# Edge path: one-hot segment masks built on the Scalar engine from a negated slot table instead of on the Vector engine

A Trainium2 kernel in raw Bass, reviewed for correctness before it was run.

## The reference

~~~python
import numpy as np
import jax
import jax.numpy as jnp
def _softmax(x, axis=-1):
    return jax.nn.softmax(x, axis=axis)
def _gelu(x):
    return jax.nn.gelu(x, approximate=True)
def _silu(x):
    return jax.nn.silu(x)
def _sigmoid(x):
    return jax.nn.sigmoid(x)
def _layernorm(x, axis=-1, eps=1e-05):
    m = jnp.mean(x, axis=axis, keepdims=True)
    v = jnp.var(x, axis=axis, keepdims=True)
    return (x - m) / jnp.sqrt(v + eps)
def _scatter_add(tgt, idx, src, axis=0):
    return tgt.at[idx].add(src)
def _segment_sum(src, seg, n):
    return jax.ops.segment_sum(src, seg, n)
kernel_name = 'mk_gnn_preln_d1_gnn_r8_3109e3'
def setup_inputs(seed: int=0):
    np.random.seed(seed)
    _w = jnp.asarray
    def _rec_inputs():
        import jax
        import jax.numpy as jnp
        _gk = jax.random.key(seed)
        x = -0.0003713 + 1 * jax.random.normal(jax.random.fold_in(_gk, 1), (6250, 256), jnp.float32)
        _s = jax.random.randint(jax.random.fold_in(_gk, 2), (100000,), 0, 6250, jnp.int32)
        _d = jax.random.randint(jax.random.fold_in(_gk, 3), (100000,), 0, 6250, jnp.int32)
        _loop = jnp.arange(6250, dtype=jnp.int32)
        src = jnp.concatenate([_s, _d, _loop])
        dst = jnp.concatenate([_d, _s, _loop])
        _o = jnp.argsort(dst, stable=True)
        src = src[_o]
        dst = dst[_o]
        edge_attr_65 = 0.000166551 + 1.00014 * jax.random.normal(jax.random.fold_in(_gk, 11), (206250, 65), jnp.float32)
        return (x, src, dst, edge_attr_65)
    x, src, dst, edge_attr_65 = _rec_inputs()
    def _L0_gnn_setup():
        import jax, jax.numpy as jnp
        import numpy as np
        N_NODES = 6250
        N_EDGES = 100000
        D = 256
        F_EDGE = 64
        LN_EPS = 1e-05
        key = jax.random.key(seed)
        ks = jax.random.split(key, 12)
        s = 0.05
        return {'x': jax.random.normal(ks[0], (N_NODES, D), jnp.float32), 'edge_index': jax.random.randint(ks[1], (2, N_EDGES), 0, N_NODES, jnp.int64), 'edge_attr': jax.random.normal(ks[2], (N_EDGES, F_EDGE + 1), jnp.float32), 'W_e1': jax.random.normal(ks[3], (D, F_EDGE), jnp.float32) * s, 'b_e1': jnp.zeros((D,), jnp.float32), 'W_e2': jax.random.normal(ks[4], (D, D), jnp.float32) * s, 'b_e2': jnp.zeros((D,), jnp.float32), 'W_le': jax.random.normal(ks[5], (D, D), jnp.float32) * s, 'b_le': jnp.zeros((D,), jnp.float32), 'W_g1': jax.random.normal(ks[6], (D, D), jnp.float32) * s, 'b_g1': jnp.zeros((D,), jnp.float32), 'ln_g': jnp.ones((D,), jnp.float32), 'ln_b': jnp.zeros((D,), jnp.float32), 'W_g2': jax.random.normal(ks[7], (D, D), jnp.float32) * s, 'b_g2': jnp.zeros((D,), jnp.float32)}
    _L0_gnn_all = _L0_gnn_setup()
    _L0_gnn_in = {k: v for k, v in _L0_gnn_all.items() if k in ('W_e1', 'b_e1', 'W_e2', 'b_e2', 'W_le', 'b_le', 'W_g1', 'b_g1', 'ln_g', 'ln_b', 'W_g2', 'b_g2')}
    del _L0_gnn_all
    return {'x': x, 'src': src, 'dst': dst, 'edge_attr_65': edge_attr_65, 'L0_gnn_W_e1': _L0_gnn_in['W_e1'], 'L0_gnn_b_e1': _L0_gnn_in['b_e1'], 'L0_gnn_W_e2': _L0_gnn_in['W_e2'], 'L0_gnn_b_e2': _L0_gnn_in['b_e2'], 'L0_gnn_W_le': _L0_gnn_in['W_le'], 'L0_gnn_b_le': _L0_gnn_in['b_le'], 'L0_gnn_W_g1': _L0_gnn_in['W_g1'], 'L0_gnn_b_g1': _L0_gnn_in['b_g1'], 'L0_gnn_ln_g': _L0_gnn_in['ln_g'], 'L0_gnn_ln_b': _L0_gnn_in['ln_b'], 'L0_gnn_W_g2': _L0_gnn_in['W_g2'], 'L0_gnn_b_g2': _L0_gnn_in['b_g2']}
def reference(x, src, dst, edge_attr_65, L0_gnn_W_e1, L0_gnn_b_e1, L0_gnn_W_e2, L0_gnn_b_e2, L0_gnn_W_le, L0_gnn_b_le, L0_gnn_W_g1, L0_gnn_b_g1, L0_gnn_ln_g, L0_gnn_ln_b, L0_gnn_W_g2, L0_gnn_b_g2):
    import jax
    import jax.numpy as jnp
    def _L0_gnn_ref(x, edge_index, edge_attr, W_e1, b_e1, W_e2, b_e2, W_le, b_le, W_g1, b_g1, ln_g, ln_b, W_g2, b_g2):
        import jax, jax.numpy as jnp
        import numpy as np
        N_NODES = 6250
        N_EDGES = 100000
        D = 256
        F_EDGE = 64
        LN_EPS = 1e-05
        polarity = jnp.clip(edge_attr[:, 0:1], 0.0, 1.0)
        raw = edge_attr[:, 1:]
        e = jax.nn.relu(raw @ W_e1.T + b_e1) @ W_e2.T + b_e2
        gated = e * (polarity + 0.01)
        edge_emb = gated @ W_le.T + b_le
        src, dst = (edge_index[0], edge_index[1])
        msg = jax.nn.relu(x[src] + edge_emb)
        aggr = jax.ops.segment_sum(msg, dst, num_segments=x.shape[0])
        h = (x + aggr) @ W_g1.T + b_g1
        mu = jnp.mean(h, axis=-1, keepdims=True)
        var = jnp.mean(jnp.square(h - mu), axis=-1, keepdims=True)
        hn = (h - mu) * jax.lax.rsqrt(var + LN_EPS) * ln_g + ln_b
        return jax.nn.relu(hn) @ W_g2.T + b_g2
    edge_index = jnp.stack([src, dst])
    h = jnp.maximum(_layernorm(x, axis=-1), 0.0)
    x = x + _L0_gnn_ref(h, edge_index, edge_attr_65, L0_gnn_W_e1, L0_gnn_b_e1, L0_gnn_W_e2, L0_gnn_b_e2, L0_gnn_W_le, L0_gnn_b_le, L0_gnn_W_g1, L0_gnn_b_g1, L0_gnn_ln_g, L0_gnn_ln_b, L0_gnn_W_g2, L0_gnn_b_g2)
    return x
_drawn_inputs = setup_inputs
def setup_inputs(seed=0):
    import zlib
    import numpy as np
    out = dict(_drawn_inputs(seed))
    spreads = {'L0_gnn_b_e1': (0.0, 2.0),
     'L0_gnn_b_e2': (0.0, 0.445),
     'L0_gnn_b_le': (0.0, 0.1),
     'L0_gnn_b_g1': (0.0, 2.0),
     'L0_gnn_ln_g': (1.0, 0.2),
     'L0_gnn_ln_b': (0.0, 0.1),
     'L0_gnn_b_g2': (0.0, 0.1)}
    factors = {'edge_attr_65': 4.079, 'L0_gnn_W_e1': 4.893}
    for name, (base, spread) in spreads.items():
        noise = np.random.default_rng([zlib.crc32(name.encode()), seed]).standard_normal(out[name].shape)
        drawn = base * np.exp(spread * noise) if base else spread * noise
        out[name] = jnp.asarray(drawn.astype(out[name].dtype))
    for name, factor in factors.items():
        out[name] = (out[name] * factor).astype(out[name].dtype)
    return out
~~~

## The kernel before

This version passed the check below.

Parts that the change does not touch are left out, as marked.

~~~python
import concourse.bass as bass
from concourse import mybir
from contextlib import ExitStack
F32 = mybir.dt.float32
F32R = mybir.dt.float32r
I32 = mybir.dt.int32
ALU = mybir.AluOpType
ACT = mybir.ActivationFunctionType
AX = mybir.AxisListType
N = 6250
E = 206250
D = 256
F = 64
EPS = 1e-05
P = 128
NT = 49
NP = NT * P
LAST = N - (NT - 1) * P
ST = 125
NS = E // ST
TILES = (E + P - 1) // P
FULL = E // P
TAIL = E - FULL * P
UNITS = TILES // 4
GU = 4
GROUPS = (UNITS + GU - 1) // GU
GE = GU * 4 * P
TOP = NP - P
NR = 3
NX = 4
NODE_GROUPS = [(4 * g, min(4, NT - 4 * g)) for g in range((NT + 3) // 4)]
X_CHUNKS = [(7 * c, 7) for c in range(6)] + [(42, 6)]
def gnn(nc, x, src, dst, src_m, dst_m, pol_m, pol, first, attrT, W_e1T, b_e1, b_e1r, W_e2, b_e2, W_leT, b_le,
        W_g1T, b_g1, ln_g, ln_b, W_g2T, b_g2, out):
    ctx = ExitStack()
    with ctx:
        tables = nc.dram_tensor("gather_table", [NP, D], F32, kind="Internal").ap()
        aggd = nc.dram_tensor("aggregate_table", [NP + P, D], F32, kind="Internal").ap()
        def sb(name, shape, dt=F32, c=ctx):
            return c.enter_context(nc.sbuf_tensor(name, shape, dt))
        def sem(name, c=ctx):
            return c.enter_context(nc.semaphore(name))
        bank = [ctx.enter_context(nc.psum_tensor(f"bank{i}", [P, 512], F32)) for i in range(8)]
        ident = sb("ident", [P, P])
        ones = sb("ones", [P, P])
        iota_i = sb("iota_i", [P, P], I32)
        iota = sb("iota", [P, P])
        aggT = sb("aggT", [P, 2, NP])
        w1 = sb("w1", [P, D])
# ... lines 50 to 55 left out
        sidx = sb("sidx", [P, TILES], I32)
        slot = sb("slot", [P, TILES])
        gt = sb("gt", [P, TILES])
        base = sb("base", [P, GROUPS])
# ... lines 60 to 77 left out
        def setup():
            with ExitStack() as c:
# ... lines 80 to 93 left out
                loads = [
                    (w1[0:F, :], W_e1T), (w1[F:P, :], W_e1T),
                    (btmp[64:65, :], b_e1r[None, :]), (btmp[96:97, :], b_e1r[None, :]),
                    (b1[:, :], b_e1),
                    (we2[:, :, :], W_e2.rearrange("(k p) n -> p k n", p=P)),
                    (be2[:, :], b_e2),
                    (wle[:, :, :], W_leT.rearrange("(k p) n -> p k n", p=P)),
                    (ble[:, :], b_le[None, :].broadcast_to([P, D])),
                    (wg1[:, :, :], W_g1T.rearrange("(k p) n -> p k n", p=P)),
                    (bg1[:, :], b_g1[None, :]),
                    (lng[:, :], ln_g),
                    (lnb[:, :], ln_b),
                    (wg2[:, :, :], W_g2T.rearrange("(k p) n -> p k n", p=P)),
                    (bg2[:, :], b_g2[None, :].broadcast_to([P, D])),
                ]
                edges = [
                    (dst_i[:, 0:FULL], dst_m), (dst_i[0:TAIL, FULL:TILES], dst[FULL * P:E][:, None]),
                    (sidx[:, 0:FULL], src_m), (sidx[0:TAIL, FULL:TILES], src[FULL * P:E][:, None]),
                    (gt[:, 0:FULL], pol_m), (gt[0:TAIL, FULL:TILES], pol[FULL * P:E][:, None]),
                    (first_i[:, :], first[None, :].broadcast_to([P, GROUPS])),
                ]
                @block.sync
# ... lines 116 to 124 left out
                def _(eng):
                    eng.memset(dst_i[:, FULL:TILES], 0).then_inc(s_z, 1)
                    eng.memset(sidx[:, FULL:TILES], 0).then_inc(s_z, 1)
                    eng.memset(gt[:, FULL:TILES], 0.0).then_inc(s_z, 1)
                    eng.memset(ident[:, :], 0.0).then_inc(s_m, 1)
                    eng.memset(ones[:, :], 1.0)
                    eng.memset(onr[:, :].bitcast(F32), 1.0)
                    eng.memset(c2r[:, :].bitcast(F32), 0.0)
                    eng.memset(w1r[:, 1, :].bitcast(F32), 0.0).then_inc(s_m, 1)
                    eng.iota(iota_i[:, :], pattern=[[1, P]], base=0, channel_multiplier=0).then_inc(s_io, 1)
                    eng.wait_ge(s_m, 1)
                    eng.affine_select(out=ident[:, :], in_=ident[:, :], compare_op=ALU.not_equal, fill=1.0,
                                      base=0, pattern=[[-1, P]], channel_multiplier=1)
                @block.tensor
                def _(eng):
                    eng.wait_ge(s_w, 16 * len(loads))
                    for k in range(2):
                        for m in range(2):
                            eng.matmul(bank[0][:, D * k:D * k + D], we2[:, m, P * k:P * k + P], wle[:, m, :],
                                       start=(m == 0), stop=(m == 1))
                    for m in range(2):
                        last = eng.matmul(bank[1][0:1, 0:D], be2[:, m:m + 1], wle[:, m, :],
                                          start=(m == 0), stop=(m == 1))
                    last.then_inc(s_c, 1)
                    eng.wait_ge(s_bad, 1)
                    eng.wait_ge(s_m, 2)
                    eng.matmul(bank[2][0:1, 0:1], bad[:, 0:1], ones[:, 0:1], start=True, stop=True).then_inc(s_f, 1)
                @block.vector
                def _(eng):
                    n = [0]
                    def link(ins):
                        n[0] += 1
                        ins.then_inc(s_v, 1)
                        eng.wait_ge(s_v, n[0])
                    eng.wait_ge(s_io, 1)
                    eng.tensor_copy(iota[:, :], iota_i[:, :])
                    eng.memset(low2[:, :], 0.0)
                    eng.wait_ge(s_i, 16 * len(edges))
                    eng.tensor_copy(base[:, :], first_i[:, :])
                    eng.tensor_copy(slot[:, :], dst_i[:, :])
                    link(eng.tensor_scalar(gt[:, :], gt[:, :], 0.0, 1.0, ALU.max, ALU.min))
                    link(eng.tensor_scalar(gt[:, :], gt[:, :], 0.01, None, ALU.add))
                    link(eng.tensor_scalar(base[:, :], base[:, :], float(TOP), None, ALU.min))
                    eng.tensor_copy(base_i[:, :], base[0:1, :])
                    w = 4 * GU
                    m = FULL // w
                    sv = slot[:, 0:m * w].rearrange("p (g k) -> p g k", k=w)
                    bv = base[:, 0:m].rearrange("p (g k) -> p g k", k=1).broadcast_to([P, m, w])
                    eng.tensor_tensor(sv, sv, bv, ALU.subtract)
                    link(eng.tensor_scalar(slot[:, m * w:TILES], slot[:, m * w:TILES], base[:, m:m + 1], None, ALU.subtract))
                    eng.tensor_reduce(low2[:, 0:1], slot[:, 0:FULL], axis=AX.X, op=ALU.max)
                    eng.tensor_reduce(low2[:, 1:2], slot[:, 0:FULL], axis=AX.X, op=ALU.min)
                    eng.tensor_copy(low2[0:TAIL, 2:3], slot[0:TAIL, FULL:TILES])
                    link(eng.tensor_copy(low2[0:TAIL, 3:4], slot[0:TAIL, FULL:TILES]))
                    link(eng.tensor_scalar(low2[:, 0:4:2], low2[:, 0:4:2], float(P - 1), None, ALU.is_gt))
                    link(eng.tensor_scalar(low2[:, 1:4:2], low2[:, 1:4:2], 0.0, None, ALU.is_lt))
                    eng.tensor_reduce(bad[:, 0:1], low2[:, :], axis=AX.X, op=ALU.max).then_inc(s_bad, 1)
                    eng.wait_ge(s_c, 1)
                    eng.wait_ge(s_m, 2)
                    link(eng.tensor_copy(wc[:, :, :], bank[0][:, :].rearrange("p (k n) -> p k n", k=2)))
                    link(eng.tensor_copy(c2[:, :], bank[1][0:1, 0:D]))
                    eng.tensor_copy(c2r[0:1, :], c2[:, :])
                    eng.tensor_copy(wcr[:, 0, :, :], wc[:, :, :])
                    eng.tensor_copy(w1r[:, 0, :], w1[:, :])
                    link(eng.tensor_copy(btmr[64:65, :], btmp[64:65, :]))
                    link(eng.tensor_copy(btmr[96:97, :], btmp[96:97, :]))
                    eng.tensor_tensor(c2r[32:33, :], c2[:, :], c2r[0:1, :].bitcast(F32), ALU.subtract)
                    eng.tensor_tensor(wcr[:, 1, :, :], wc[:, :, :], wcr[:, 0, :, :].bitcast(F32), ALU.subtract)
                    eng.tensor_tensor(w1r[0:F, 1, :], w1[0:F, :], w1r[0:F, 0, :].bitcast(F32), ALU.subtract)
                    eng.tensor_copy(w1r[64:65, 1, :], btmp[64:65, :])
                    eng.tensor_tensor(w1r[96:97, 1, :], btmp[96:97, :], btmr[96:97, :].bitcast(F32), ALU.subtract)
                    eng.wait_ge(s_f, 1)
                    eng.tensor_copy(flag_i[:, :], bank[2][0:1, 0:1])
        def node_prelude(tag):
            with ExitStack() as c:
                x_sb = sb(f"x_sb{tag}", [P, NT, D], F32, c)
                xn = sb(f"xn{tag}", [P, 2, 4, D], F32, c)
                h = sb(f"h{tag}", [P, 2, 4, D], F32, c)
                hb = sb(f"hb{tag}", [P, 2, 4, D], F32, c)
                s_z = sem(f"s_z{tag}", c)
                s_x = [sem(f"s_x{tag}_{i}", c) for i in range(len(X_CHUNKS) + 1)]
                s_st = sem(f"s_st{tag}", c)
                s_ag = sem(f"s_ag{tag}", c)
                s_sq = sem(f"s_sq{tag}", c)
                s_rs = sem(f"s_rs{tag}", c)
                s_n = sem(f"s_n{tag}", c)
                s_h = sem(f"s_h{tag}", c)
                s_hb = sem(f"s_hb{tag}", c)
                s_o = [sem(f"s_o{tag}_{i}", c) for i in range(2)]
                s_t = sem(f"s_t{tag}", c)
                s_e = sem(f"s_e{tag}", c)
                block = c.enter_context(nc.Block())
                @block.sync
                def _(eng):
                    for i, (t, n) in enumerate(X_CHUNKS):
                        eng.dma_start(x_sb[:, t:t + n, :],
                                      x[t * P:(t + n) * P, :].rearrange("(t p) d -> p t d", p=P)).then_inc(s_x[i], 16)
                    eng.wait_ge(s_z, 1)
                    eng.dma_start(x_sb[0:LAST, NT - 1, :], x[(NT - 1) * P:N, :]).then_inc(s_x[-1], 16)
                    for g, (t, n) in enumerate(NODE_GROUPS):
                        eng.wait_ge(s_hb, g + 1)
                        eng.dma_start(tables[t * P:(t + n) * P, :].rearrange("(t p) d -> p t d", p=P),
                                      hb[:, g % 2, 0:n, :]).then_inc(s_o[g % 2], 16)
                    for i in range(2):
                        eng.wait_ge(s_o[i], 16 * len(range(i, len(NODE_GROUPS), 2)))
                @block.vector
                def _(eng):
                    eng.memset(x_sb[96:P, NT - 1, :], 0.0).then_inc(s_z, 1)
                    for i, (t, n) in enumerate(X_CHUNKS + [(NT - 1, 1)]):
                        eng.wait_ge(s_x[i], 16)
                        for k in range(t, t + n):
                            last = eng.bn_stats(st[:, k, :], x_sb[:, k, :])
                    last.then_inc(s_st, 1)
                    eng.wait_ge(s_st, 1)
                    for k in range(NT):
                        last = eng.bn_aggr(mv[:, k, :], st[:, k, :])
                    last.then_inc(s_ag, 1)
                    eng.wait_ge(s_ag, 1)
                    eng.tensor_scalar(rs[:, :], mv[:, :, 1], EPS, None, ALU.add).then_inc(s_ag, 1)
                    eng.wait_ge(s_sq, 1)
                    eng.reciprocal(rs[:, :], rs[:, :]).then_inc(s_rs, 1)
                    eng.wait_ge(s_rs, 1)
                    for g, (t, n) in enumerate(NODE_GROUPS):
                        if g >= 2:
                            eng.wait_ge(s_h, g - 1)
                        for k in range(n):
                            last = eng.tensor_scalar(xn[:, g % 2, k, :], x_sb[:, t + k, :], mv[:, t + k, 0:1],
                                                     rs[:, t + k:t + k + 1], ALU.subtract, ALU.mult)
                        last.then_inc(s_n, 1)
                def evacuate(eng, g):
                    t, n = NODE_GROUPS[g]
                    eng.wait_ge(s_t, g + 1)
                    for k in range(2):
                        last = eng.copy(aggT[:, k, t * P:(t + n) * P], bank[2 * (g % 2) + k][:, 0:n * P])
                    last.then_inc(s_e, 1)
                @block.scalar
                def _(eng):
                    eng.wait_ge(s_ag, 2)
                    eng.activation(rs[:, :], rs[:, :], ACT.Sqrt).then_inc(s_sq, 1)
                    for g, (t, n) in enumerate(NODE_GROUPS):
                        eng.wait_ge(s_n, g + 1)
                        if g >= 2:
                            eng.wait_ge(s_hb, g - 1)
                            eng.wait_ge(s_t, g - 1)
                        eng.activation(h[:, g % 2, 0:n, :], xn[:, g % 2, 0:n, :], ACT.Relu).then_inc(s_h, 1)
                        if g >= 1:
                            evacuate(eng, g - 1)
                    evacuate(eng, len(NODE_GROUPS) - 1)
                @block.gpsimd
                def _(eng):
                    for g, (t, n) in enumerate(NODE_GROUPS):
                        eng.wait_ge(s_h, g + 1)
                        if g >= 2:
                            eng.wait_ge(s_o[g % 2], 16 * (g // 2))
                        for k in range(n):
                            last = eng.tensor_tensor(hb[:, g % 2, k, :], h[:, g % 2, k, :], ble[:, :], ALU.add)
                        last.then_inc(s_hb, 1)
                @block.tensor
                def _(eng):
                    for g, (t, n) in enumerate(NODE_GROUPS):
                        eng.wait_ge(s_h, g + 1)
                        if g >= 2:
                            eng.wait_ge(s_e, g - 1)
                        for j in range(n):
                            for k in range(2):
                                last = eng.transpose(bank[2 * (g % 2) + k][:, j * P:j * P + P],
                                                     h[:, g % 2, j, k * P:k * P + P], ident[:, :])
                        last.then_inc(s_t, 1)
        def edge_path():
            with ExitStack() as c:
                raw = sb("raw", [F, NR, 1024], F32, c)
                m1 = sb("m1", [P, 2, 512], F32R, c)
                m2 = sb("m2", [P, 2, 512], F32R, c)
                hh = sb("hh", [P, 2, 2, 512], F32R, c)
                hl = sb("hl", [P, 2, 2, 512], F32R, c)
                hx = sb("hx", [P, NX, 4, D], F32, c)
                mh = sb("mh", [P, 2, 4, D], F32R, c)
                ml = sb("ml", [P, 2, 4, D], F32R, c)
                oh = sb("oh", [P, 2, 4, P], F32R, c)
                agw = sb("agw", [P, 2, D], F32, c)
                r_load = [sem(f"r_load{i}", c) for i in range(NR)]
                r_hx = [sem(f"r_hx{i}", c) for i in range(NX)]
                r_m2 = sem("r_m2", c)
                r_rh = sem("r_rh", c)
                r_rl = sem("r_rl", c)
                r_l1 = sem("r_l1", c)
                r_hh = sem("r_hh", c)
                r_hl = sem("r_hl", c)
                r_l2 = sem("r_l2", c)
                r_t = sem("r_t", c)
                r_mh = sem("r_mh", c)
                r_ml = sem("r_ml", c)
                r_oh = sem("r_oh", c)
                r_sg = sem("r_sg", c)
                r_ev = sem("r_ev", c)
                r_tr = sem("r_tr", c)
                r_ad = sem("r_ad", c)
                LA = [bank[0], bank[1]]
                LB = [bank[2], bank[3], bank[4], bank[5]]
                SG = [bank[6], bank[7]]
                block = c.enter_context(nc.Block())
                @block.sync
                def _(eng):
                    for n in range((UNITS + 1) // 2):
                        if n >= NR:
                            eng.wait_ge(r_rh, 2 * (n - NR) + 2)
                            eng.wait_ge(r_rl, 2 * (n - NR) + 2)
                        w = min(1024, E - 1024 * n)
                        eng.dma_start(raw[:, n % NR, 0:w], attrT[1:1 + F, 1024 * n:1024 * n + w]).then_inc(r_load[n % NR], 16)
                @block.gpsimd
                def _(eng):
                    for u in range(UNITS):
                        if u >= NX:
                            eng.wait_ge(r_t, 2 * (u - NX) + 2)
                        for j in range(4):
                            t = 4 * u + j
                            eng.indirect_dma_start(out=hx[:, u % NX, j, :], out_offset=None, in_=tables,
                                                   in_offset=bass.IndirectOffsetOnAxis(ap=sidx[:, t:t + 1], axis=0)
                                                   ).then_inc(r_hx[u % NX], 16)
                def part(u):
                    return raw[:, (u // 2) % NR, 512 * (u % 2):512 * (u % 2) + 512]
                def loaded(eng, u):
                    eng.wait_ge(r_load[(u // 2) % NR], 16 * ((u // 2) // NR + 1))
                @block.scalar
                def _(eng):
                    def raw_high(u):
                        loaded(eng, u)
                        if u >= 2:
                            eng.wait_ge(r_l1, 2 * (u - 2) + 2)
                        eng.copy(m1[0:F, u % 2, :], part(u))
                        eng.copy(m2[0:F, u % 2, :], part(u)).then_inc(r_rh, 1)
                    def hidden_high(u):
                        if u >= 2:
                            eng.wait_ge(r_l2, 2 * (u - 2) + 2)
                        for k in range(2):
                            eng.wait_ge(r_l1, 2 * u + k + 1)
                            eng.activation(hh[:, u % 2, k, :], LA[k][:, :], ACT.Relu).then_inc(r_hh, 1)
                    def message_high(u):
                        if u >= 2:
                            eng.wait_ge(r_sg, u - 1)
                        for q in range(2):
                            eng.wait_ge(r_t, 2 * u + q + 1)
                            eng.activation(mh[:, u % 2, 2 * q:2 * q + 2, :],
                                           LB[(2 * u + q) % 4][:, :].rearrange("p (j n) -> p j n", j=2),
                                           ACT.Relu).then_inc(r_mh, 1)
                    def window_out(g):
                        eng.wait_ge(r_sg, min(GU * g + GU, UNITS))
                        if g >= 2:
                            eng.wait_ge(r_tr, g - 1)
                        eng.copy(agw[:, g % 2, :], SG[g % 2][:, 0:D]).then_inc(r_ev, 1)
                    raw_high(0)
                    raw_high(1)
                    hidden_high(0)
                    for u in range(UNITS):
                        if u + 1 < UNITS:
                            hidden_high(u + 1)
                        if u + 2 < UNITS:
                            raw_high(u + 2)
                        message_high(u)
                        if u % GU == 0 and u >= GU:
                            window_out(u // GU - 1)
                    window_out(GROUPS - 1)
                @block.vector
                def _(eng):
                    def raw_low(u):
                        loaded(eng, u)
                        eng.wait_ge(r_rh, u + 1)
                        eng.tensor_tensor(m1[F:P, u % 2, :], part(u), m1[0:F, u % 2, :].bitcast(F32),
                                          ALU.subtract).then_inc(r_rl, 1)
                    def hidden_low(u):
                        if u >= 2:
                            eng.wait_ge(r_l2, 2 * (u - 2) + 2)
                        for k in range(2):
                            eng.wait_ge(r_hh, 2 * u + k + 1)
                            eng.scalar_tensor_tensor(out=hl[:, u % 2, k, :], in0=LA[k][:, :], scalar=0.0,
                                                     in1=hh[:, u % 2, k, :].bitcast(F32),
                                                     op0=ALU.max, op1=ALU.subtract).then_inc(r_hl, 1)
                    def onehot(u):
                        if u >= 2:
                            eng.wait_ge(r_sg, u - 1)
                        for j in range(4):
                            t = 4 * u + j
                            last = eng.tensor_scalar(oh[:, u % 2, j, :], iota[:, :], slot[:, t:t + 1], None, ALU.is_equal)
                        last.then_inc(r_oh, 1)
                    def total(u):
                        eng.wait_ge(r_hx[u % NX], 64 * (u // NX + 1))
                        for q in range(2):
                            eng.wait_ge(r_l2, 2 * u + q + 1)
                            for j in range(2):
                                t = 4 * u + 2 * q + j
                                b = LB[(2 * u + q) % 4][:, D * j:D * j + D]
                                last = eng.scalar_tensor_tensor(out=b, in0=b, scalar=gt[:, t:t + 1],
                                                                in1=hx[:, u % NX, 2 * q + j, :],
                                                                op0=ALU.mult, op1=ALU.add)
                            last.then_inc(r_t, 1)
                    def message_low(u):
                        if u >= 2:
                            eng.wait_ge(r_sg, u - 1)
                        for q in range(2):
                            eng.wait_ge(r_mh, 2 * u + q + 1)
                            eng.scalar_tensor_tensor(out=ml[:, u % 2, 2 * q:2 * q + 2, :].rearrange("p j n -> p (j n)"),
                                                     in0=LB[(2 * u + q) % 4][:, :], scalar=0.0,
                                                     in1=mh[:, u % 2, 2 * q:2 * q + 2, :].rearrange("p j n -> p (j n)").bitcast(F32),
                                                     op0=ALU.max, op1=ALU.subtract).then_inc(r_ml, 1)
                    def window_add(g):
                        b0 = eng.value_load(base_i[0:1, g:g + 1], min_val=0, max_val=TOP)
                        eng.wait_ge(r_tr, g + 1)
                        if g >= 1:
                            eng.wait_ge(r_ad, g)
                        to = aggT[:, :, bass.ds(b0, P)]
                        eng.tensor_tensor(to, to, SG[g % 2][:, 0:2 * P].rearrange("p (k n) -> p k n", k=2),
                                          ALU.add).then_inc(r_ad, 1)
                    eng.memset(m2[64:P, :, :].bitcast(F32), 0.0).then_inc(r_m2, 1)
                    eng.wait_ge(r_m2, 1)
                    eng.memset(m2[64:65, :, :].bitcast(F32), 1.0)
                    eng.memset(m2[96:97, :, :].bitcast(F32), 1.0).then_inc(r_m2, 1)
                    raw_low(0)
                    raw_low(1)
                    hidden_low(0)
                    for u in range(UNITS):
                        if u + 1 < UNITS:
                            hidden_low(u + 1)
                        if u + 2 < UNITS:
                            raw_low(u + 2)
                        onehot(u)
                        total(u)
                        message_low(u)
                        if u % GU == 2 and u >= GU:
                            window_add(u // GU - 1)
                    if (UNITS - 1) % GU < 2:
                        window_add(GROUPS - 2)
                    window_add(GROUPS - 1)
                @block.tensor
                def _(eng):
                    def first_layer(u):
                        eng.wait_ge(r_rl, u + 1)
                        if u == 0:
                            eng.wait_ge(r_m2, 2)
                        for k in range(2):
                            if u >= 1:
                                eng.wait_ge(r_hl, 2 * (u - 1) + k + 1)
                            eng.matmul(LA[k][:, :], w1r[:, 0, k * P:k * P + P], m1[:, u % 2, :], start=True, stop=False)
                            eng.matmul(LA[k][:, :], w1r[:, 1, k * P:k * P + P], m2[:, u % 2, :],
                                       start=False, stop=True).then_inc(r_l1, 1)
                    def second_layer(u):
                        eng.wait_ge(r_hh, 2 * u + 2)
                        eng.wait_ge(r_hl, 2 * u + 2)
                        for q in range(2):
                            if u >= 2:
                                eng.wait_ge(r_ml, 2 * (u - 2) + q + 1)
                            for j in range(2):
                                o = LB[(2 * u + q) % 4][:, D * j:D * j + D]
                                e0 = (2 * q + j) * P
                                eng.matmul(o, onr[:, :], c2r[:, :], start=True, stop=False)
                                for k in range(2):
                                    eng.matmul(o, hh[:, u % 2, k, e0:e0 + P], wcr[:, 0, k, :], start=False, stop=False)
                                    eng.matmul(o, hh[:, u % 2, k, e0:e0 + P], wcr[:, 1, k, :], start=False, stop=False)
                                    last = eng.matmul(o, hl[:, u % 2, k, e0:e0 + P], wcr[:, 0, k, :],
                                                      start=False, stop=(k == 1))
                            last.then_inc(r_l2, 1)
                    def segment(u):
                        g = u // GU
                        eng.wait_ge(r_ml, 2 * u + 2)
                        eng.wait_ge(r_oh, u + 1)
                        if u % GU == 0 and g >= 2:
                            eng.wait_ge(r_ad, g - 1)
                        ends = u % GU == GU - 1 or u == UNITS - 1
                        for j in range(4):
                            o = SG[g % 2][:, 0:D]
                            eng.matmul(o, oh[:, u % 2, j, :], mh[:, u % 2, j, :], start=(u % GU == 0 and j == 0), stop=False)
                            last = eng.matmul(o, oh[:, u % 2, j, :], ml[:, u % 2, j, :], start=False, stop=(ends and j == 3))
                        last.then_inc(r_sg, 1)
                    def window_turn(g):
                        eng.wait_ge(r_ev, g + 1)
                        for k in range(2):
                            last = eng.transpose(SG[g % 2][:, k * P:k * P + P], agw[:, g % 2, k * P:k * P + P], ident[:, :])
                        last.then_inc(r_tr, 1)
                    first_layer(0)
                    for u in range(UNITS):
                        if u + 1 < UNITS:
                            first_layer(u + 1)
                        second_layer(u)
# ... lines 507 to 514 left out
        def general_path(tag):
            with ExitStack() as c:
# ... lines 517 to 544 left out
                with nc.Block() as block:
# ... lines 546 to 551 left out
                    def _(eng):
                        eng.memset(low[:, :], 1.0).then_inc(s1, 1)
                        eng.iota(tr_i[:, :], pattern=[[0, 1]], base=NP, channel_multiplier=1).then_inc(s2, 1)
                        eng.wait_ge(s1, 1)
                        eng.affine_select(out=low[:, :], in_=low[:, :], compare_op=ALU.is_gt, fill=0.0,
# ... lines 557 to 575 left out
                with nc.Fori(0, NS) as i:
# ... lines 577 to 587 left out
                    with nc.Block() as block:
                        @block.sync
                        def _(eng):
                            e0 = i * ST
                            eng.dma_start(raw[:, :], attrT[1:1 + F, bass.ds(e0, ST)]).then_inc(sl, 16)
                            eng.dma_start(pl[:, :], pol[bass.ds(e0, ST)][:, None]).then_inc(sl, 16)
                            eng.dma_start(si[:, :], src[bass.ds(e0, ST)][:, None]).then_inc(sl, 16)
                            eng.dma_start(di[:, :], dst[bass.ds(e0, ST)][:, None]).then_inc(sl, 16)
                            eng.dma_start(dbi[:, :], dst[bass.ds(e0, ST)][None, :].broadcast_to([ST, ST])).then_inc(sl, 16)
                        @block.gpsimd
                        def _(eng):
                            eng.wait_ge(sl, 80)
                            eng.indirect_dma_start(out=hx[:, :], out_offset=None, in_=tables,
                                                   in_offset=bass.IndirectOffsetOnAxis(ap=si[:, 0:1], axis=0)).then_inc(sg, 16)
                            eng.wait_ge(s_ss, 1)
                            eng.indirect_dma_start(out=aggd,
                                                   out_offset=bass.IndirectOffsetOnAxis(ap=ti[:, 0:1], axis=0),
                                                   in_=ssum[:, :], in_offset=None, compute_op=ALU.add).then_inc(s_sc, 16)
                            eng.wait_ge(s_sc, 16)
                        @block.tensor
# ... lines 608 to 619 left out
                        def _(eng):
                            eng.wait_ge(s_l1, 1)
                            for k in range(2):
                                last = eng.activation(hid[:, k, :], bank[k][:, 0:ST], ACT.Relu, bias=b1[:, k:k + 1])
                            last.then_inc(s_hid, 1)
                        @block.vector
                        def _(eng):
# ... lines 627 to 632 left out
                            link(eng.tensor_scalar(gate[:, :], pl[:, :], 0.0, 1.0, ALU.max, ALU.min))
                            link(eng.tensor_scalar(gate[:, :], gate[:, :], 0.01, None, ALU.add))
                            link(eng.tensor_copy(df[:, :], di[:, :]))
                            link(eng.tensor_copy(dbf[:, :], dbi[:, :]))
                            link(eng.tensor_scalar(eq[:, :], dbf[:, :], df[:, 0:1], None, ALU.is_equal))
                            link(eng.tensor_tensor(lm[:, :], eq[:, :], low[0:ST, 0:ST], ALU.mult))
                            link(eng.tensor_reduce(cnt[:, :], lm[:, :], axis=AX.X, op=ALU.max))
                            link(eng.tensor_tensor(dl[:, :], tr[0:ST, :], df[:, :], ALU.subtract))
                            link(eng.tensor_tensor(dup[:, :], dl[:, :], cnt[:, :], ALU.mult))
                            link(eng.tensor_tensor(tf[:, :], dup[:, :], df[:, :], ALU.add))
                            link(eng.tensor_copy(ti[:, :], tf[:, :]))
                            eng.wait_ge(s_l2, 1)
                            eng.wait_ge(sg, 16)
                            link(eng.scalar_tensor_tensor(out=msg[:, :], in0=bank[2][0:ST, 0:D], scalar=gate[:, 0:1],
                                                          in1=hx[:, :], op0=ALU.mult, op1=ALU.add))
                            eng.tensor_scalar(msr[:, :], msg[:, :], 0.0, None, ALU.max).then_inc(s_ms, 1)
                            eng.wait_ge(s_sum, 1)
                            eng.tensor_copy(ssum[:, :], bank[3][0:ST, 0:D]).then_inc(s_ss, 1)
# ... lines 651 to 677 left out
        def epilogue():
            with ExitStack() as c:
# ... lines 680 to 732 left out
                def _(eng):
# ... lines 734 to 740 left out
                    eng.wait_ge(s_ag, 1)
                    eng.tensor_scalar(rs[:, :], mv[:, :, 1], EPS, None, ALU.add).then_inc(s_ag, 1)
                    eng.wait_ge(s_sq, 1)
                    eng.reciprocal(rs[:, :], rs[:, :]).then_inc(s_rs, 1)
# ... lines 745 to 752 left out
                    for g, (t, n) in enumerate(NODE_GROUPS):
                        for j in range(n):
                            last = eng.tensor_scalar(g1[:, t + j, :], g1[:, t + j, :], mv[:, t + j, 0:1],
                                                     rs[:, t + j:t + j + 1], ALU.subtract, ALU.mult)
                        last.then_inc(s_n, 1)
                        if g >= 2:
# ... lines 759 to 768 left out
                def _(eng):
# ... lines 770 to 774 left out
                    for g, (t, n) in enumerate(NODE_GROUPS):
# ... lines 776 to 779 left out
                        for k in range(2):
                            last = eng.activation(rT[:, g % 2, k, 0:n * P], bank[2 * (g % 2) + k][:, 0:n * P], ACT.Relu,
                                                  bias=lnb[:, k:k + 1], scale=lng[:, k:k + 1])
                        last.then_inc(s_r, 1)
                @block.sync
# ... lines 785 to 806 left out
def kernel(**inputs):
# ... lines 808 to 828 left out
    for name, a in data:
        a = _np.ascontiguousarray(a)
        arrays[f"in_{name}"] = a
        args.append(nc.dram_tensor(f"in_{name}", a.shape, _mybir.dt.from_np(a.dtype), kind="ExternalInput").ap())
    o = nc.dram_tensor("out_0", (N, D), _mybir.dt.float32, kind="ExternalOutput").ap()
# ... lines 834 to 837 left out
~~~

## The change

The Vector engine carries most of the elementwise load in the edge loop, so the change moves the one-hot masks for the segment matmul to the Scalar engine. Setup negates `slot` once, after the window check has used it. The Scalar engine then computes `|iota - slot|` into a new double-buffered tile `away`, with the negated slot as per-partition bias. A second activation over all four tiles of the unit forms `relu(1 - away)`, which is 1 at the slot and 0 elsewhere. A new semaphore `r_aw` links the two steps, and the increments of `r_oh` move to the Scalar engine.

~~~diff
--- before.py
+++ after.py
@@ -178,8 +178,9 @@
                     link(eng.tensor_copy(low2[0:TAIL, 3:4], slot[0:TAIL, FULL:TILES]))
                     link(eng.tensor_scalar(low2[:, 0:4:2], low2[:, 0:4:2], float(P - 1), None, ALU.is_gt))
                     link(eng.tensor_scalar(low2[:, 1:4:2], low2[:, 1:4:2], 0.0, None, ALU.is_lt))
                     eng.tensor_reduce(bad[:, 0:1], low2[:, :], axis=AX.X, op=ALU.max).then_inc(s_bad, 1)
+                    eng.tensor_scalar(slot[:, :], slot[:, :], -1.0, None, ALU.mult)
                     eng.wait_ge(s_c, 1)
                     eng.wait_ge(s_m, 2)
                     link(eng.tensor_copy(wc[:, :, :], bank[0][:, :].rearrange("p (k n) -> p k n", k=2)))
                     link(eng.tensor_copy(c2[:, :], bank[1][0:1, 0:D]))
@@ -300,8 +301,9 @@
                 hx = sb("hx", [P, NX, 4, D], F32, c)
                 mh = sb("mh", [P, 2, 4, D], F32R, c)
                 ml = sb("ml", [P, 2, 4, D], F32R, c)
                 oh = sb("oh", [P, 2, 4, P], F32R, c)
+                away = sb("away", [P, 2, 4, P], F32, c)
                 agw = sb("agw", [P, 2, D], F32, c)
                 r_load = [sem(f"r_load{i}", c) for i in range(NR)]
                 r_hx = [sem(f"r_hx{i}", c) for i in range(NX)]
                 r_m2 = sem("r_m2", c)
@@ -314,8 +316,9 @@
                 r_t = sem("r_t", c)
                 r_mh = sem("r_mh", c)
                 r_ml = sem("r_ml", c)
                 r_oh = sem("r_oh", c)
+                r_aw = sem("r_aw", c)
                 r_sg = sem("r_sg", c)
                 r_ev = sem("r_ev", c)
                 r_tr = sem("r_tr", c)
                 r_ad = sem("r_ad", c)
@@ -366,8 +369,21 @@
                             eng.wait_ge(r_t, 2 * u + q + 1)
                             eng.activation(mh[:, u % 2, 2 * q:2 * q + 2, :],
                                            LB[(2 * u + q) % 4][:, :].rearrange("p (j n) -> p j n", j=2),
                                            ACT.Relu).then_inc(r_mh, 1)
+                    def onehot(u):
+                        if u >= 2:
+                            eng.wait_ge(r_oh, u - 1)
+                        for j in range(4):
+                            t = 4 * u + j
+                            last = eng.activation(away[:, u % 2, j, :], iota[:, :], ACT.Abs, bias=slot[:, t:t + 1])
+                        last.then_inc(r_aw, 1)
+                    def onehot_end(u):
+                        eng.wait_ge(r_aw, u + 1)
+                        if u >= 2:
+                            eng.wait_ge(r_sg, u - 1)
+                        eng.activation(oh[:, u % 2, :, :], away[:, u % 2, :, :], ACT.Relu, bias=1.0,
+                                       scale=-1.0).then_inc(r_oh, 1)
                     def window_out(g):
                         eng.wait_ge(r_sg, min(GU * g + GU, UNITS))
                         if g >= 2:
                             eng.wait_ge(r_tr, g - 1)
@@ -379,9 +395,11 @@
                         if u + 1 < UNITS:
                             hidden_high(u + 1)
                         if u + 2 < UNITS:
                             raw_high(u + 2)
+                        onehot(u)
                         message_high(u)
+                        onehot_end(u)
                         if u % GU == 0 and u >= GU:
                             window_out(u // GU - 1)
                     window_out(GROUPS - 1)
                 @block.vector
@@ -398,15 +416,8 @@
                             eng.wait_ge(r_hh, 2 * u + k + 1)
                             eng.scalar_tensor_tensor(out=hl[:, u % 2, k, :], in0=LA[k][:, :], scalar=0.0,
                                                      in1=hh[:, u % 2, k, :].bitcast(F32),
                                                      op0=ALU.max, op1=ALU.subtract).then_inc(r_hl, 1)
-                    def onehot(u):
-                        if u >= 2:
-                            eng.wait_ge(r_sg, u - 1)
-                        for j in range(4):
-                            t = 4 * u + j
-                            last = eng.tensor_scalar(oh[:, u % 2, j, :], iota[:, :], slot[:, t:t + 1], None, ALU.is_equal)
-                        last.then_inc(r_oh, 1)
                     def total(u):
                         eng.wait_ge(r_hx[u % NX], 64 * (u // NX + 1))
                         for q in range(2):
                             eng.wait_ge(r_l2, 2 * u + q + 1)
@@ -445,9 +456,8 @@
                         if u + 1 < UNITS:
                             hidden_low(u + 1)
                         if u + 2 < UNITS:
                             raw_low(u + 2)
-                        onehot(u)
                         total(u)
                         message_low(u)
                         if u % GU == 2 and u >= GU:
                             window_add(u // GU - 1)
~~~

## The check

The check is the build for the chip, then a run in the instruction-level simulator with its race detector on. The run must end, and the outputs must be finite and agree with the reference within bounds. The ways it can end:

A. it passes
B. a data race: two accesses to the same memory (SBUF, PSUM or DRAM) that nothing orders, a PSUM bank conflict among them
C. a semaphore race: a wait that different increments can meet, or an increment or clear that is not ordered with a wait and can change what the wait sees
D. deadlock or hang: instructions wait on each other for ever, whether the build finds the cycle, the simulator stops, or the run times out
E. NaN or inf turns up in an output or on the way
F. wrong values: finite, but they differ from the reference by more than the check allows
G. a read of memory that was never written or still holds another tile's data, or an access out of bounds
H. the build refuses the kernel: no space, an operand or instruction that the hardware rules do not allow, or a check of the builder such as low-precision accumulation
I. the chip stops the program with an error

## The review, before the run

**Negating `slot` in setup.** The new in-place `tensor_scalar(slot, slot, -1.0, None, ALU.mult)` must follow every use of the positive values.
- The two `tensor_reduce` calls and two `tensor_copy` calls into `low2` are the last reads. The second copy is linked, and two more links follow before the negation.
- The write `tensor_tensor(sv, sv, bv, ALU.subtract)` is followed by the linked tail subtraction.
- `bad` is reduced from `low2`, so the fallback decision still sees the original sign.
- The negation has no increment of its own. `wcr` and `w1r` also cross to later blocks through the end of the setup block, so the reliance is not new.
- In the code shown, only the one-hot reads `slot` after setup. The general path loads its own `di`.

**`away` (Scalar writes, Scalar reads).**
- Write then read: `wait_ge(r_aw, u + 1)` follows one increment per unit, placed on the last of four in-order activations.
- Reuse: `onehot(u)` overwrites the half read by `onehot_end(u - 2)`. `wait_ge(r_oh, u - 1)` needs ends 0 to u-2, which is exact. At u = 2 it waits for 1, and `onehot_end(0)` has been issued.
- All four `j` are written before the read, so no unwritten bytes are read.

**`oh` (Scalar writes, Tensor reads).**
- `segment(u)` keeps `wait_ge(r_oh, u + 1)`, with one increment per unit and 403 in all.
- Reuse of a half waits for `r_sg` at u-1, meaning segments 0 to u-2 are done.
- `r_oh` and `r_aw` are each incremented by the Scalar engine alone, so no wait can be met by a foreign increment.

**Waits removed from Vector.** The old `onehot(u)` also held Vector at `r_sg >= u-1` before `total(u)`.
- `total` writes the LB banks after `r_l2`. `second_layer(u)` itself waits for `r_ml` of unit u-2, which follows `r_mh`.
- `message_low` has its own `r_sg` wait for `ml`. `window_add` waits for `r_tr`.
- Nothing leaned on the removed wait. PSUM handoffs between Scalar and Vector still go through `r_hh`, `r_t`, `r_mh` and `r_tr`.

**Deadlock.** `r_oh` for unit u now arrives after `message_high(u)`, which waits for `r_t` of u.
- `segment(u)` already needed `r_ml` of u, which needs `r_mh` of u, so no new cycle edge appears.
- `onehot_end(u)` waits for the same `r_sg` value that `message_high(u)` has just passed.
- `window_out` after unit u needs `segment(u-1)`, whose mask was finished a trip earlier.

**Numerics.** Slots and iota are small integers, so `iota + (-slot)` is exact in fp32. The distance is 0 or at least 1, and `relu(1 - d)` is exactly 1 or 0. Both survive the float32r output.
- Padded rows 42 to 127 of tile 1611 have dst 0, so negated slot equals base, close to 6144. The distance is far above 1 and the mask is 0, as with `is_equal`.
- A negated zero gives -0.0, which is harmless in the add.

**Build.**
- `away` costs 2·4·128·4 = 4096 bytes per partition. The edge path's own tiles rise from 75776 to 79872. The resident tiles visible are dominated by `aggT` at 50176 and three tables of 6448, so a total near 170 KiB fits under roughly 208 KiB.
- One semaphore is added.
- Shapes are `[P, 128]` with a `[P, 1]` bias, then `[P, 4, 128]` on both sides. Scalar already writes float32r in `mh`.
- The Trainium skill's ScalarE page lists abs and relu as filler present in every table set, and allows immediate scale and bias.

**Least trusted place.** `ACT.Relu, bias=1.0, scale=-1.0` together with `ACT.Abs`: the shown code has used neither a non-zero immediate bias nor Abs before. A builder or simulator gap there is the main remaining risk. The unlinked negation of `slot` comes next.

Chances: A 89, B 3, C 1, D 1, E 1, F 2, G 0, H 3, I 0.

Forecast: A.

## The result

The version passed the check.

## Which parts matter

Each of these was run through the same check:

- the change without its part at lines 402 to 449 (from `def onehot(u):`) of the kernel before: failed with a data race ("RaceCondition: Single-core race (core 0) / READ(oh) without proper synchronization with prior op WRITE(oh) which is Activation instruction #64, but this READ is only synchronized with Activation instructions through #63. / Prior Instruction I-6559 : ACT Activation wait:S[r_aw]>=1 out=[dt.float32r@oh_set:[[1024, 128], [1, 512]]] in=[dt.float32@away_set:[[1024, 128], [1, 512]], 1, -1, 0] func=ActivationFunctionType.Relu  update:S[r_oh]++1")

## Why

The change passes because `oh` and `away` are each written by Scalar alone, and the waits on `r_oh` and `r_aw` count increments from Scalar alone.

**`r_oh` has one owner.** `segment(u)` on Tensor waits with `eng.wait_ge(r_oh, u + 1)` before it reads `oh`. Vector's `onehot` is deleted, both the function and its call. The only increment left is the one on `onehot_end(u)`, so a count of u+1 means that Scalar has finished masks 0 to u.

The run with the Vector part left in place decides this. Vector's `onehot(0)` has no wait of its own ahead of its mask writes, since u is below 2, and it also ends in `last.then_inc(r_oh, 1)`. Tensor can then pass `r_oh` at 1 on Vector's increment while Scalar's write is still to come.

The race detector reported a read of `oh` "without proper synchronization with prior op WRITE(oh) which is Activation instruction #64". It named an activation with "wait:S[r_aw]>=1", which is `onehot_end(0)`, because that wait is u + 1.

The report adds that the read is synchronized "through #63". In Scalar's order the activation just before `onehot_end(0)` is the second one of `message_high(0)`. Tensor is ordered behind that one through `r_mh` and `r_ml`. Only `r_oh` can carry the last step, and a second producer spoils it. The read can only be a `segment` matmul, since no other shown code reads `oh`.

**`away` is ordered by its own semaphores.** The write precedes the read through `eng.wait_ge(r_aw, u + 1)`. Reuse of a half waits with `eng.wait_ge(r_oh, u - 1)`, meaning ends 0 to u-2. At u = 2 it needs 1, which `onehot_end(0)` has already supplied in program order. Asking for `u` there would still be reachable, since `onehot_end(u - 1)` precedes it. Asking for `u + 1` would wait for an end that stands later in the same stream, and Scalar would stop (not run).

**No new cycle arises.** In Scalar's order `message_high(u)` comes before `onehot_end(u)`. `message_high(u)` waits for `r_t` of u from Vector's `total(u)`, which does not need mask u. `segment(u)` already needed `r_ml` of u, and so `r_mh` of u.

**The wait removed from Vector was not needed elsewhere.** `message_low(u)` has its own `r_sg` wait for `ml`, `total(u)` waits for `r_l2`, and `window_add` waits for `r_tr`.

**The negation comes late enough.** It follows every read of the positive `slot` into `low2`, with linked instructions between. Moved ahead of those reductions, in-window slots of 1 or more would turn negative and set `bad` (not run). Left out, the mask would mark `iota + slot = 0`, which is wrong for every in-window slot but 0 (not run).

**The numbers are exact.** Both terms are small integers. The distance is 0 or at least 1, so `relu(1 - d)` is 1 or 0.

**What is not settled.** The negation has no increment of its own, so its order before the edge path rests on something later, such as the end of the setup block. The pass agrees with that, but no run isolates it. Leaving out only the `r_aw` wait, or only the `away` reuse wait, was not run.

## On a chip

The Trainium skill's ScalarE page lists abs and relu as filler in every table set and puts both in the 1-ULP budget, so exact masks are plausible on a chip, but no chip run is shown. Whether moving the masks to Scalar saves time is also open: that page gives about 93 ns more for each `[128,1]` pointer operand, and four such activations are now issued per unit. Nothing shown measures it.

## The review in hindsight

The forecast was right. The step that decided it was: "`r_oh` and `r_aw` are each incremented by the Scalar engine alone, so no wait can be met by a foreign increment." The run with Vector's `onehot` kept breaks that property, restores Vector's writes to `oh` as well, and ends in a data race on `oh`.

The review placed least trust in the Abs and Relu operands, which no printed run isolates, while the one place that a run shows to carry the result, sole ownership of `r_oh`, got a single closing sentence. It also did not say what a second producer would do.

Two smaller supports were thin. The SBUF total "near 170 KiB" goes beyond the tiles it counted, although the 4096 bytes for `away` and the 79872 for the edge path are correct. The order of the negation before the edge path was argued by likeness to `wcr` and `w1r`, not by a wait. Neither led the forecast astray.

## What to carry to other kernels

When a producer moves from one engine to another, check that the old producer and its semaphore increment are both gone. A consumer that waits on a count cannot tell which engine supplied it, and here a leftover producer turned a correct wait into a data race. Then follow the consumer's other waits and see how far into the new producer's stream they reach: in this kernel they stopped one activation short of the write.
